# A change to a kernel

A Trainium2 kernel in raw Bass. Each change is traced through the code before it is run; then its result is given, and at the end why.

## The inputs

The reference program's inputs, by name, type and shape:

~~~text
x: float32 [8, 256, 256]
ctx_1024: float32 [8, 256, 256]
mask_1x1xSxS2_ik0: int32 [1, 1, 256, 256]
L0_xattn_Wq: float32 [256, 256]
L0_xattn_bq: float32 [256]
L0_xattn_Wk: float32 [256, 256]
L0_xattn_bk: float32 [256]
L0_xattn_Wv: float32 [256, 256]
L0_xattn_bv: float32 [256]
L0_xattn_Wo: float32 [256, 256]
L0_xattn_bo: float32 [256]
L0_ffn_gate_w: float32 [256, 8]
L0_ffn_w1: float32 [8, 256, 512]
L0_ffn_b1: float32 [8, 512]
L0_ffn_ln1_g: float32 [8, 512]
L0_ffn_ln1_b: float32 [8, 512]
L0_ffn_w2: float32 [8, 512, 256]
L0_ffn_b2: float32 [8, 256]
L0_ffn_ln_g: float32 [256]
L0_ffn_ln_b: float32 [256]
L1_xattn_Wq: float32 [256, 256]
L1_xattn_Wk: float32 [256, 256]
L1_xattn_Wv: float32 [256, 256]
L1_xattn_Wu: float32 [256, 256]
L1_xattn_bu: float32 [256]
L1_ffn_wg: float32 [32, 256]
L1_ffn_w1: float32 [32, 256, 256]
L1_ffn_w2: float32 [32, 256, 256]
L1_ffn_w3: float32 [32, 256, 256]
L1_ffn_sw1: float32 [256, 256]
L1_ffn_sw2: float32 [256, 256]
L1_ffn_sw3: float32 [256, 256]
~~~

## The kernel

This version passes the check below. Parts that the changes do not touch are left out, as marked.

~~~python
import numpy as np
import concourse.bass as bass
from concourse import mybir
from contextlib import ExitStack
fp32 = mybir.dt.float32
fp32r = mybir.dt.float32r
bf16 = mybir.dt.bfloat16
int32 = mybir.dt.int32
ALU = mybir.AluOpType
ACT = mybir.ActivationFunctionType
AX = mybir.AxisListType
P = 128
B, S, D = 8, 256, 256
N = B * S
NT = N // P
TB = S // P
KT = D // P
H, DH = 16, 16
# ... lines 19 to 39 left out
class Program:
# ... lines 41 to 52 left out
    def pool_dma_sem(self, name):
        return self.lasting.enter_context(self.nc.semaphore(name))
# ... lines 55 to 77 left out
    def sb(self, name, shape, dtype):
        size = int(np.prod(shape[1:])) * (2 if dtype == bf16 else 4)
        at = self.top
        self.top = (at + size + 31) // 32 * 32
        assert self.top <= self.limit, (name, self.top)
        return self.nc.alloc_sbuf_tensor_at(name, shape, dtype, offset=at)
    def scratch(self, name, shape, dtype):
        return self.nc.dram_tensor(name, shape, dtype, kind="Internal").ap()
# ... lines 86 to 94 left out
def load_constants(p):
# ... lines 96 to 107 left out
    c["identb"] = p.sb("identb", [P, P], bf16)
    c["mask_qk"] = p.sb("mask_qk", [P, TB, S], bf16)
# ... lines 110 to 116 left out
    with nc.Block() as block:
# ... lines 118 to 124 left out
        def _(pool):
            nc.gpsimd.memset(c["ident"][:], 0.0).then_inc(ident_zero, 1)
            nc.gpsimd.memset(c["identb"][:], 0.0).then_inc(ident_zero, 1)
            nc.gpsimd.memset(c["zero_row"][:], 0.0).then_inc(made, 1)
            pool.wait_ge(ident_zero, 2)
            for n in ("ident", "identb"):
# ... lines 131 to 137 left out
class KeysAndValues:
    STORES = 3 * 16
    def __init__(self, p, c, l):
# ... lines 141 to 146 left out
        self.ps_k = [self.psum.enter_context(nc.psum_tensor(f"ps_k{l}{u}", [P, KT, S], fp32)) for u in (0, 1)]
# ... lines 148 to 195 left out
    def high(self, act, b, u):
# ... lines 197 to 199 left out
        for m in range(KT):
            if self.l == 0:
                ins = nc.scalar.activation(self.kk[u][:, 0, m], self.ps_k[u][:, m], ACT.Identity, bias=c["bk0"][:, m:m + 1])
            else:
                ins = nc.scalar.activation(self.kk[u][:, 0, m], self.ps_k[u][:, m], ACT.Copy)
        ins.then_inc(self.high_done, 1)
    def low(self, dve, b, u):
# ... lines 207 to 209 left out
        for m in range(KT):
            high = self.kk[u][:, 0, m].bitcast(fp32)
            if self.l == 0:
                ins = nc.vector.scalar_tensor_tensor(self.kk[u][:, 1, m], self.ps_k[u][:, m], c["bk0"][:, m:m + 1],
                                                     high, ALU.add, ALU.subtract)
            else:
                ins = nc.vector.tensor_tensor(self.kk[u][:, 1, m], self.ps_k[u][:, m], high, ALU.subtract)
        ins.then_inc(self.emptied, 1)
        dve.wait_ge(self.projected, b * 2 + 2 + 4)
        for t in range(TB):
            heads = self.ps_v[u][:, t].rearrange("p (h e) -> p h e", h=H)
            if self.l == 0:
                ins = nc.vector.tensor_tensor(self.vv[u][:, t, :, 0:DH], heads,
                                              c["bv0"][:].rearrange("p (h e) -> p h e", h=H), ALU.add)
            else:
                ins = nc.vector.tensor_copy(self.vv[u][:, t, :, 0:DH], heads)
        ins.then_inc(self.emptied, 1)
class Queries:
    def __init__(self, p, c, l):
        nc = self.nc = p.nc
        self.c, self.l, self.X = c, l, c["x"]
# ... lines 231 to 237 left out
        self.ps_t = [self.psum.enter_context(nc.psum_tensor(f"ps_xt{l}{u}", [P, KT, S], fp32)) for u in (0, 1)]
        self.ps_q = [self.psum.enter_context(nc.psum_tensor(f"ps_q{l}{u}", [P, KT, S], fp32)) for u in (0, 1)]
# ... lines 240 to 257 left out
    def norm(self, dve, b, u):
        dve.wait_ge(self.xt_done, b + 1)
        for t in range(TB):
            tile = b * TB + t
            ins = self.nc.vector.tensor_scalar(self.xn[u][:, t], self.X[:, bass.ds(tile, 1), :].rearrange("p o d -> p (o d)"),
                                               self.mv[:, bass.ds(tile, 1), 0], self.rstd[:, bass.ds(tile, 1)],
                                               ALU.subtract, ALU.mult)
        ins.then_inc(self.xn_done, 1)
    def low(self, dve, b, u):
        nc = self.nc
        dve.wait_ge(self.q_high, b + 1)
        for m in range(KT):
            high = self.qq[u][:, 0, m].bitcast(fp32)
            if self.l == 0:
                ins = nc.vector.scalar_tensor_tensor(self.qq[u][:, 1, m], self.ps_q[u][:, m], self.c["bq0"][:, m:m + 1],
                                                     high, ALU.add, ALU.subtract)
            else:
                ins = nc.vector.tensor_tensor(self.qq[u][:, 1, m], self.ps_q[u][:, m], high, ALU.subtract)
        ins.then_inc(self.q_low, 1)
# ... lines 277 to 305 left out
    def high(self, act, b, u):
# ... lines 307 to 309 left out
        for m in range(KT):
            if self.l == 0:
                ins = nc.scalar.activation(self.qq[u][:, 0, m], self.ps_q[u][:, m], ACT.Identity, bias=self.c["bq0"][:, m:m + 1])
            else:
                ins = nc.scalar.activation(self.qq[u][:, 0, m], self.ps_q[u][:, m], ACT.Copy)
        ins.then_inc(self.q_high, 1)
# ... lines 316 to 325 left out
def first_projections(p, c):
# ... lines 327 to 329 left out
    c["bv0"] = p.sb("bv0", [P, D], fp32)
    raw_w = {w: p.sb(f"{w}_in", [P, KT, D], fp32) for w in ("wq0", "wk1", "wq1")}
    ordered = p.sem("wk0_ordered")
    q_loaded, rest_loaded, scaled = p.sem("q_weights_loaded"), p.sem("constants_loaded"), p.sem("constants_scaled")
    kv, q = KeysAndValues(p, c, 0), Queries(p, c, 0)
    p.top = start
    x_stats = p.sem("x_stats_done")
    with nc.Block() as block:
        @block.sync
        def _(sp):
            sp.dma_start(c["bv0"][:], across_partitions(d["bv0"], D)).then_inc(c["kv_loaded"], 16)
            in_steps(sp, B, [(0, on(sp, kv.load)), (2, on(sp, kv.store)), (3, on(sp, q.store))])
            kv.end(sp)
            q.end(sp)
        @block.gpsimd
        def _(pool):
            q.invert(pool, 1, range(NT))
        @block.tensor
        def _(pe):
            kv.begin_pe(pe)
            q.begin_pe(pe)
            pe.wait_ge(c["kv_loaded"], KV_LOADS)
            pe.wait_ge(ordered, 1)
            in_steps(pe, B, [(0, on(pe, kv.project)), (0, on(pe, q.transposes)), (1, on(pe, q.project))])
        @block.scalar
        def _(act):
            kv.begin_act(act)
            q.begin_act(act)
            act.dma_start(raw_w["wq0"][:], d["wq0"]).then_inc(q_loaded, 16)
            load_by_element(act, c["bq0"], d["bq0"], q_loaded)
            act.dma_start(raw[:, 0], d["mask_qk"]).then_inc(rest_loaded, 16)
            act.dma_start(raw[:, 1], d["mask_kq"]).then_inc(rest_loaded, 16)
            for w in ("wo0", "wk1", "wv1", "wq1", "wo1"):
                act.dma_start((raw_w[w] if w in raw_w else c[w])[:], d[w]).then_inc(rest_loaded, 16)
            for n in ("bo0", "bo1"):
                act.dma_start(c[n][:], across_partitions(d[n], D)).then_inc(rest_loaded, 16)
            act.wait_ge(c["wk0_loaded"], 16)
            nc.scalar.activation(by_head(c["wk0"]), by_element(c["wk0_in"]), ACT.Copy).then_inc(ordered, 1)
            act.wait_ge(c["kv_loaded"], KV_LOADS)
            in_steps(act, B, [(0, on(act, kv.high)), (0, on(act, q.copy)), (1, on(act, q.high))])
        @block.vector
        def _(dve):
            kv.begin_dve(dve)
            q.begin_dve(dve)
            dve.wait_ge(c["x_loaded"], 16)
            for t in range(NT):
                nc.vector.bn_stats(c["stats"][:, t], c["x"][:, t]).then_inc(x_stats, 1)
            dve.wait_ge(x_stats, NT)
            q.aggregate(dve, range(NT))
            dve.wait_ge(q_loaded, 16 + HM * 16)
            nc.vector.tensor_scalar(by_head(c["wq0"]), by_element(raw_w["wq0"]), DH ** -0.5, None, ALU.mult).then_inc(scaled, 1)
            nc.vector.tensor_scalar(c["bq0"][:], c["bq0"][:], DH ** -0.5, None, ALU.mult).then_inc(scaled, 1)
            dve.wait_ge(scaled, 2)
            dve.wait_ge(q.rstd_done, 1)
            in_steps(dve, B, [(0, on(dve, q.norm)), (0, on(dve, kv.low)), (2, on(dve, q.low))])
            dve.wait_ge(rest_loaded, 16 * 9)
            for n, m in enumerate(("mask_qk", "mask_kq")):
                nc.vector.tensor_scalar(c[m][:], raw[:, n], 0, NEG, ALU.is_equal, ALU.mult).then_inc(scaled, 1)
            nc.vector.tensor_scalar(by_head(c["wq1"]), by_element(raw_w["wq1"]), D ** -0.5, None, ALU.mult).then_inc(scaled, 1)
            nc.vector.tensor_copy(by_head(c["wk1"]), by_element(raw_w["wk1"])).then_inc(scaled, 1)
            dve.wait_ge(scaled, 6)
    q.psum.close()
    kv.psum.close()
def attention(p, c, l, R, fill):
    nc = p.nc
    masked = l == 0
    in_rows = l in ROWS_OF_MAXIMA
    HH = H // 2
    assert HH == HM
    start = p.top
    KS = [p.sb(f"k_stack{l}{u}", [STACK, H, S], fp32r) for u in (0, 1)]
    QS = [p.sb(f"q_stack{l}{u}", [STACK, H, S], fp32r) for u in (0, 1)]
    V = [p.sb(f"v{l}{u}", [P, TB, H, HV], fp32) for u in (0, 1)]
    NMAX = [p.sb(f"neg_max{l}{u}", [P, TB, H], fp32) for u in (0, 1)]
    if in_rows:
        MT = p.sb(f"neg_max_t{l}", [HH, 2, 2, S], fp32r)
    else:
        NM2 = p.sb(f"neg_max_parts{l}", [P, 2, TB, 2, HH], fp32)
        MT = p.sb(f"neg_max_t{l}", [P, 2, S], fp32r)
        SEL = p.sb(f"one_head{l}", [P, HH, P], fp32r)
# ... lines 410 to 415 stand in the diff
    p.top = start
    psum = ExitStack()
    ps_s = [psum.enter_context(nc.psum_tensor(f"ps_s{l}{u}", [P, TB, S], fp32)) for u in (0, 1)]
    ps_p = [psum.enter_context(nc.psum_tensor(f"ps_p{l}{u}", [P, TB, S], fp32)) for u in (0, 1)]
    ps_v = psum.enter_context(nc.psum_tensor(f"ps_vt{l}", [P, 512], fp32))
    ps_o = psum.enter_context(nc.psum_tensor(f"ps_o{l}", [P, TB, 512], fp32))
    ps_m = psum.enter_context(nc.psum_tensor(f"ps_m{l}", [P, 512], fp32))
    ps_y = ps_o[:, 0].rearrange("p (t d) -> p t d", t=TB)
    X = c["x"]
    first_set, stacks_set = p.sem(f"first_stacks_set{l}"), p.sem(f"stacks_set{l}")
    loaded = [[p.sem(f"kqv_loaded{l}{u}{part}") for part in (0, 1)] for u in (0, 1)]
    scored = p.sem(f"scored{l}")
    reduced = p.sem(f"max_reduced{l}")
    max_turned = p.sem(f"max_turned{l}")
    max_split = p.sem(f"max_split{l}")
    max_copied, maxima_set = p.sem(f"max_copied{l}"), p.sem(f"maxima_set{l}")
    max_loaded = [p.sem(f"max_loaded{l}{part}") for part in (0, 1)]
    shifted = p.sem(f"scores_shifted{l}")
    probs_done = p.sem(f"probs_done{l}")
    mixed = p.sem(f"values_mixed{l}")
    o_scaled, o_turned, ot_copied = p.sem(f"o_scaled{l}"), p.sem(f"o_turned{l}"), p.sem(f"ot_copied{l}")
    vt_copied, vt_turned = p.sem(f"vt_copied{l}"), p.sem(f"vt_turned{l}")
    y_done, x_added, bias_added = p.sem(f"y_done{l}"), p.sem(f"x_added{l}"), p.sem(f"bias_added{l}")
    v_loaded = [p.sem(f"v_loaded{l}{u}") for u in (0, 1)]
    LOADS = 6 * 16
    G = H // HQ
    UNITS = (2, 1, 2, 1, 2, 1, 1, 1, 1, 1, 1, 1, 1, 0, 0, 0)
    TURN_MAXIMA = {9: 0, 15: 1}
    assert sum(UNITS) == H and sum(UNITS[:8]) >= HH
    TURN_MIXED = {11: 0, 13: 1, 15: 2}
    MIX_LAST, TURN_LAST, NORMALISE, TURN_O, COPY_O, PROJECT, ADD = 1, 2, 3, 6, 7, 8, 9
    R_TURN, R_COPY, R_LOGITS, R_EXP, R_NORM, R_COUNT = 0, 1, 2, 4, 14, 13
    R_CHOOSE = {5: (0,), 6: (1,), 7: (2,), 8: (3, 4), 9: (5,), 10: (6,), 11: (7,), 12: (8,), 13: (9,)}
    R_PLACE = {13: (0,), 14: (1,), 15: (2, 3)}
    def units(h):
        return range(sum(UNITS[:h]), sum(UNITS[:h + 1]))
    def exists(b, ahead):
        return not isinstance(b, int) or 0 <= b + ahead < B
    def each_batch(engine, f):
        f(0, 0)
        f(1, 1)
        with engine.Fori(0, B // 2 - 2) as i:
            f(i * 2 + 2, 0)
            f(i * 2 + 3, 1)
        f(B - 2, 0)
        f(B - 1, 1)
    with nc.Block() as block:
        @block.gpsimd
        def _(pool):
            nc.gpsimd.memset(QS[0][32:64].bitcast(fp32), 0.0).then_inc(first_set, 1)
            nc.gpsimd.memset(QS[0][ROW_PAD:STACK].bitcast(fp32), 0.0).then_inc(first_set, 1)
            nc.gpsimd.memset(KS[0][ROW_PAD:STACK].bitcast(fp32), 1.0).then_inc(first_set, 1)
            nc.gpsimd.memset(QS[1][32:64].bitcast(fp32), 0.0).then_inc(stacks_set, 1)
            nc.gpsimd.memset(QS[1][ROW_PAD:STACK].bitcast(fp32), 0.0).then_inc(stacks_set, 1)
            nc.gpsimd.memset(KS[1][32:64].bitcast(fp32), 0.0).then_inc(stacks_set, 1)
            nc.gpsimd.memset(KS[1][ROW_PAD:STACK].bitcast(fp32), 1.0).then_inc(stacks_set, 1)
            pool.wait_ge(first_set, 4)
            pool.wait_ge(stacks_set, 4)
            R.begin_pool(pool)
            def batch(b, u):
                if exists(b, -2) and l == 1:
                    R.keep_turned(pool, b - 2)
                if exists(b, 0):
                    for t in range(TB):
                        at = X[:, bass.ds(b * TB + t, 1), :].rearrange("p o d -> p (o d)")
                        nc.gpsimd.tensor_tensor(at, at, c[f"bo{l}"][:], ALU.add).then_inc(bias_added, 1)
                if exists(b, -1):
                    R.invert(pool, b - 1)
                    if l == 0:
                        R.keep_xn(pool, b - 1, 1 - u)
                if exists(b, -2) and l == 1:
                    R.scatter(pool, b - 2, u)
            each_batch(pool, batch)
            batch(B, 0)
            if l == 1:
                R.keep_turned(pool, B - 1)
                pool.wait_ge(R.xt_kept, B + 1)
            else:
                pool.wait_ge(R.xn_kept, B + 2)
        @block.sync
        def _(sp):
            def load(b, u, part):
                if exists(b, -2):
                    sp.wait_ge(shifted, (b - 2) * H + (part + 1) * HH)
                heads = slice(part * HH, (part + 1) * HH)
                for name, buf, parts in (("kd", KS[u], (0, 1, 0)), ("qd", QS[u], (0, 0, 1))):
                    for row, hl in enumerate(parts):
                        src = c[f"{name}{l}"][hl, bass.ds(b, 1), part].rearrange("o (e h) t -> (o e) (h t)", h=HH)
                        sp.dma_start(buf[row * DH:(row + 1) * DH, heads].rearrange("e h t -> e (h t)").bitcast(fp32), src)\
                            .then_inc(loaded[u][part], 16)
            def load_v(b, u):
                sp.wait_ge(mixed, b * H + H)
                sp.dma_start(V[u][:].rearrange("p t h e -> p (t h e)"),
                             c[f"vd{l}"][bass.ds(b, 1)].rearrange("o p e -> p (o e)")).then_inc(v_loaded[u], 16)
            def maxima(b, u, part):
                sp.wait_ge(max_split, b * 4 + part * 2 + 2)
                for low in (0, 1):
                    sp.dma_start(QS[u][ROW_MAX + low:ROW_MAX + low + 1, part * HH:(part + 1) * HH].bitcast(fp32),
                                 MT[:, part, low].bitcast(fp32)).then_inc(max_loaded[part], 16)
            sp.dma_start(R.gate[:], p.dram[f"m{l}_gate_w"]).then_inc(R.gate_loaded, 16)
            sp.wait_ge(first_set, 4)
            load(0, 0, 0)
            load(0, 0, 1)
            load_v(0, 0)
            sp.wait_ge(stacks_set, 4)
            load(1, 1, 0)
            if in_rows:
                maxima(0, 0, 0)
                maxima(0, 0, 1)
            def batch(b, u):
                if exists(b, 1):
                    load(b + 1, 1 - u, 1)
                if in_rows and exists(b, -1):
                    maxima(b, u, 1)
                if exists(b, 1):
                    load_v(b + 1, 1 - u)
                if fill:
                    fill(sp, b)
                if exists(b, 2):
                    load(b + 2, u, 0)
                if in_rows and exists(b, 1):
                    maxima(b + 1, 1 - u, 0)
            each_batch(sp, batch)
            if fill:
                sp.wait_ge(c["filled"], B * c["FILLS"] * 16)
        @block.tensor
        def _(pe):
            pe.sem_inc(mixed, 2 * H)
            pe.sem_inc(vt_turned, 2)
            def score(b, u, n):
                if n % HH == 0:
# ... lines 547 to 558 stand in the diff
                    pe.wait_ge(reduced, b * H + (part + 1) * HH + 2)
                else:
                    pe.wait_ge(max_split, b * 4 + part * 2 + 2)
                for qt in range(TB):
                    if in_rows:
                        last = nc.tensor.transpose(ps_m[0:HH, qt * P:(qt + 1) * P], NMAX[u][:, qt, part * HH:(part + 1) * HH],
                                                   c["ident"][:])
                    else:
                        last = nc.tensor.transpose(ps_m[0:2 * HH, qt * P:(qt + 1) * P],
                                                   NM2[:, part, qt].rearrange("p a h -> p (a h)"), c["ident"][:])
                last.then_inc(max_turned, 1)
            def shift(b, u, h):
                pe.wait_ge(probs_done, b * H + h + 1)
                bank = ps_p[h % 2]
                if masked:
                    nc.tensor.matmul(bank[:].rearrange("p t k -> p (t k)"), c["identb"][:],
                                     c["mask_kq"][:].rearrange("p t k -> p (t k)"), start=True, stop=False)
                if not in_rows:
                    nc.tensor.matmul(bank[:], SEL[:, h % HH], MT[:, h // HH].unsqueeze(1).broadcast_to([P, TB, S]),
                                     start=not masked, stop=False)
                rows = STACK if in_rows else ROW_PAD + 1
                for kt in range(TB):
                    last = nc.tensor.matmul(bank[:, kt], KS[u][0:rows, h, kt * P:(kt + 1) * P], QS[u][0:rows, h],
                                            start=in_rows and not masked, stop=not masked and in_rows or kt == TB - 1)
                last.then_inc(shifted, 1)
            def maxima_taken(b, part):
                if in_rows:
                    pe.wait_ge(max_split, b * 4 + part * 2 + 2)
                else:
                    pe.wait_ge(max_copied, b * 2 + part + 1)
            def mix(b, u, g):
                pe.wait_ge(probs_done, b * H + (g + 1) * HQ + 2)
                pe.wait_ge(vt_copied, b * G + g + 1)
                if g == 0:
                    pe.wait_ge(v_loaded[u], (use_of(b, u) + 1) * 16)
                for kt in range(TB):
                    for j in range(HQ):
                        h = g * HQ + j
                        last = nc.tensor.matmul(ps_v[j * HV:(j + 1) * HV, 0:S], V[u][:, kt, h], PT[:, h % NP, kt],
                                                start=kt == 0, stop=kt == TB - 1)
                last.then_inc(mixed, HQ)
            def turn_mixed(b, g):
                pe.wait_ge(vt_copied, b * G + g + 2)
                if g == 0:
                    pe.wait_ge(o_scaled, b + 1)
                    pe.wait_ge(x_added, b + 1)
                for qt in range(TB):
                    last = nc.tensor.transpose(ps_o[:, qt, g * P:(g + 1) * P], VT[:, g % 2, qt * P:(qt + 1) * P], c["ident"][:])
                last.then_inc(vt_turned, 1)
            def turn_o(b):
                pe.wait_ge(o_scaled, b + 2)
                if isinstance(b, int) and b == 0:
                    maxima_taken(b + 1, 0)
                for k in range(KT):
                    for t in range(TB):
                        last = nc.tensor.transpose(ps_m[:, k * S + t * P:k * S + (t + 1) * P], O[:, t, k * P:(k + 1) * P],
                                                   c["ident"][:])
                last.then_inc(o_turned, 1)
            def project(b):
                pe.wait_ge(ot_copied, b + 1)
                for t in range(TB):
                    for k in range(KT):
                        last = nc.tensor.matmul(ps_y[:, t], OT[:, k, t * P:(t + 1) * P], c[f"wo{l}"][:, k],
                                                start=k == 0, stop=k == KT - 1)
                last.then_inc(y_done, 1)
            R.begin_pe(pe)
            for n in range(HH):
                score(0, 0, n)
            turn_maxima(0, 0, 0)
            for n in range(HH, H):
                score(0, 0, n)
            maxima_taken(0, 0)
            turn_maxima(0, 0, 1)
            pe.wait_ge(stacks_set, 4)
            if not in_rows:
                pe.wait_ge(maxima_set, 2)
            def batch(b, u):
                for h in range(H):
                    if h % HH == 0:
                        if in_rows:
                            pe.wait_ge(max_loaded[h // HH], b * 32 + 32)
                        else:
                            pe.wait_ge(max_copied, b * 2 + h // HH + 1)
                    shift(b, u, h)
                    if exists(b, 1):
                        for n in units(h):
                            score(b + 1, 1 - u, n)
                    if h % HQ == MIX_LAST:
                        if h > MIX_LAST:
                            mix(b, u, h // HQ - 1)
                        elif exists(b, -1):
                            mix(b - 1, 1 - u, G - 1)
                    if exists(b, -2):
                        if h == R_TURN:
                            maxima_taken(b, 1)
                            R.turn(pe, b - 2, u, ps_m)
                        if h == R_LOGITS:
                            R.logits(pe, b - 2, ps_m)
                        if h == R_COUNT:
                            if exists(b, 1):
                                maxima_taken(b + 1, 0)
                            R.count(pe, b - 2, ps_m)
                    if exists(b, -1):
                        if h == TURN_LAST:
                            turn_mixed(b - 1, G - 1)
                        if h == TURN_O:
                            if exists(b, -2):
                                pe.wait_ge(R.exp_done, b * TB)
                            turn_o(b - 1)
                        if h == PROJECT:
                            project(b - 1)
                    if exists(b, 1) and h in TURN_MAXIMA:
                        if TURN_MAXIMA[h] == 1 and exists(b, -2):
                            pe.wait_ge(R.places_read, b)
                        turn_maxima(b + 1, 1 - u, TURN_MAXIMA[h])
                    if h in TURN_MIXED:
                        turn_mixed(b, TURN_MIXED[h])
            each_batch(pe, batch)
            mix(B - 1, (B - 1) % 2, G - 1)
            turn_mixed(B - 1, G - 1)
            R.turn(pe, B - 2, 0, ps_m)
            R.logits(pe, B - 2, ps_m)
            pe.wait_ge(R.exp_done, B * TB)
            turn_o(B - 1)
            project(B - 1)
            R.count(pe, B - 2, ps_m)
            R.turn(pe, B - 1, 1, ps_m)
            R.logits(pe, B - 1, ps_m)
            pe.wait_ge(R.exp_done, (B + 1) * TB)
            R.count(pe, B - 1, ps_m)
        @block.vector
        def _(dve):
            dve.sem_inc(reduced, 2)
            dve.sem_inc(o_scaled, 1)
# ... lines 693 to 699 stand in the diff
                    dve.wait_ge(max_loaded[part], b * 32)
                rows = ps_m[0:HH, 0:S]
                nc.vector.tensor_copy(MT[:, part, 0], rows).then_inc(max_split, 1)
                dve.wait_ge(max_split, b * 4 + part * 2 + 1)
                nc.vector.tensor_tensor(MT[:, part, 1], rows, MT[:, part, 0].bitcast(fp32), ALU.subtract).then_inc(max_split, 1)
            def split_maxima(b, u, part):
                dve.wait_ge(reduced, b * H + (part + 1) * HH + 2)
                if exists(b, -1):
                    dve.wait_ge(max_turned, b * 2 + part - 1)
                maxima = NMAX[u][:, :, part * HH:(part + 1) * HH]
                high = NM2[:, part, :, 0]
                nc.vector.tensor_copy(high.bitcast(fp32r), maxima).then_inc(max_split, 1)
                dve.wait_ge(max_split, b * 4 + part * 2 + 1)
                nc.vector.tensor_tensor(NM2[:, part, :, 1].bitcast(fp32r), maxima, high, ALU.subtract).then_inc(max_split, 1)
            sums = ps_o[:].rearrange("p t (h e) -> p t h e", h=H)
            def invert(b):
                dve.wait_ge(vt_turned, (b + 1) * G + 2)
                nc.vector.reciprocal(RINV[:], sums[:, :, :, DH]).then_inc(rinv_done, 1)
            def normalise(b, t):
                dve.wait_ge(rinv_done, b + 1)
                ins = nc.vector.tensor_tensor(O[:, t].rearrange("p (h e) -> p h e", h=H), sums[:, t, :, 0:DH],
                                              RINV[:, t].unsqueeze(2).broadcast_to([P, H, DH]), ALU.mult)
                if t == TB - 1:
                    ins.then_inc(o_scaled, 1)
            def add(b):
                dve.wait_ge(bias_added, b * TB + TB)
                dve.wait_ge(y_done, b + 1)
                at = X[:, bass.ds(b * TB, TB), :]
                nc.vector.tensor_tensor(at, ps_y[:], at, ALU.add).then_inc(x_added, 1)
            def stats(b, t):
                dve.wait_ge(x_added, b + 2)
                R.stats(dve, b, t)
            rinv_done = p.sem(f"rinv_done{l}")
            R.begin_dve(dve)
            nc.vector.memset(KS[0][32:64].bitcast(fp32), 0.0).then_inc(first_set, 1)
            if not in_rows:
                nc.vector.tensor_tensor(SEL[:], c["ident"][:, 0:HH].unsqueeze(2).broadcast_to([P, HH, P]),
                                        c["ident"][:, HH:2 * HH].unsqueeze(2).broadcast_to([P, HH, P]), ALU.add)\
                    .then_inc(maxima_set, 1)
                nc.vector.memset(MT[:].bitcast(fp32), 0.0).then_inc(maxima_set, 1)
            for part in (0, 1):
                for n in range(HH):
                    reduce(0, 0, part * HH + n)
                if in_rows:
                    split_turned(0, part)
                else:
                    split_maxima(0, 0, part)
            def batch(b, u):
                for h in range(H):
                    parts = list(R_CHOOSE.get(h, ())) if exists(b, -2) else []
                    if exists(b, 1):
                        if in_rows and h in TURN_MAXIMA:
                            split_turned(b + 1, TURN_MAXIMA[h])
                        for n in units(h):
                            reduce(b + 1, 1 - u, n)
                            if not in_rows and n % HH == HH - 1:
                                split_maxima(b + 1, 1 - u, n // HH)
                            if parts:
                                R.choose(dve, b - 2, parts.pop(0))
                    for part in parts:
                        R.choose(dve, b - 2, part)
                    if exists(b, -1):
                        if h == NORMALISE:
                            invert(b - 1)
                        if h > NORMALISE and h - NORMALISE <= TB:
                            normalise(b - 1, h - NORMALISE - 1)
                        if h == ADD:
                            add(b - 1)
                        if h > ADD + 1 and h - ADD - 1 <= TB:
                            stats(b - 1, h - ADD - 2)
                        if h == R_NORM - 1:
                            R.aggregate(dve, b - 1)
                    if exists(b, -2):
                        if h == R_EXP - 1:
                            R.top(dve, b - 2, ps_m)
                    if exists(b, -1) and h == R_NORM:
                        R.norm(dve, b - 1, 1 - u)
                    if exists(b, -2):
                        for part in R_PLACE.get(h, ()):
                            R.place(dve, b - 2, u, ps_m, part)
# ... lines 780 to 865 left out
    c["before"] = p.sb("before", [P, P], bf16)
# ... lines 867 to 892 left out
class Routing:
    def __init__(self, p, c, l, E, K):
        nc = p.nc
        self.nc, self.c, self.l, self.E, self.K = nc, c, l, E, K
        self.X = c["x"]
# ... lines 898 to 970 left out
    def stats(self, dve, r, t):
        nc = self.nc
        nc.vector.memset(self.hold[:, t:t + 1], 0.0)
        nc.vector.bn_stats(self.st[:, t], self.X[:, bass.ds(r * TB + t, 1), :].rearrange("p o d -> p (o d)"))\
# ... lines 975 to 989 left out
    def norm(self, dve, r, u):
# ... lines 991 to 994 left out
        for t in range(TB):
            ins = nc.vector.tensor_scalar(self.xn[u][:, t], self.X[:, bass.ds(r * TB + t, 1), :].rearrange("p o d -> p (o d)"),
                                          self.mv[:, t, 0:1], self.rs[:, t:t + 1], ALU.subtract, ALU.mult)
        ins.then_inc(self.xn_done, 1)
# ... lines 999 to 1001 left out
    def turn(self, pe, r, u, bank):
        pe.wait_ge(self.xn_done, r + 2)
        pe.wait_ge(self.places_read, r + 1)
        for t in range(TB):
            for k in range(KT):
                last = self.nc.tensor.transpose(bank[:, k * S + t * P:k * S + (t + 1) * P], self.xn[u][:, t, k * P:(k + 1) * P],
                                                self.c["ident"][:])
        last.then_inc(self.xt_turned, 1)
    def copy_turned(self, act, r, bank):
# ... lines 1011 to 1014 left out
        self.nc.scalar.activation(self.xnt[:].rearrange("p k t -> p (k t)"), bank[:], ACT.Copy).then_inc(self.xt_copied, 1)
# ... lines 1016 to 1018 left out
    def logits(self, pe, r, bank):
        pe.wait_ge(self.xt_copied, r + 1)
        for t in range(TB):
            for k in range(KT):
                last = self.nc.tensor.matmul(bank[:, t * self.E:(t + 1) * self.E], self.xnt[:, k, t * P:(t + 1) * P],
                                             self.gate[:, k], start=k == 0, stop=k == KT - 1)
        last.then_inc(self.logits_done, 1)
    def top(self, dve, r, bank):
        dve.wait_ge(self.logits_done, r + 2)
        dve.wait_ge(self.exp_done, r * TB + TB)
        self.nc.vector.tensor_reduce(self.ntop[:], bank[:, 0:TB * self.E].rearrange("p (t e) -> p t e", t=TB), AX.X, ALU.max,
                                     negate=True).then_inc(self.top_done, 1)
    def exp(self, act, r, bank):
        act.wait_ge(self.top_done, r + 1)
        act.wait_ge(self.step, (r + 1) * self.STEPS)
        for t in range(TB):
            self.nc.scalar.activation(self.ex[:, t], bank[:, t * self.E:(t + 1) * self.E], ACT.Exp,
                                      bias=self.ntop[:, t:t + 1]).then_inc(self.exp_done, 1)
    def chain(self, dve, r):
        def then(ins):
            ins.then_inc(self.step, 1)
# ... lines 1040 to 1043 left out
    def choose(self, dve, r, part):
# ... lines 1045 to 1053 left out
        if part == 0:
            dve.wait_ge(self.exp_done, r * TB + 2 * TB)
            then(nc.vector.tensor_reduce(total[:], self.ex[:], AX.X, ALU.add))
            ready()
            then(nc.vector.reciprocal(total[:], total[:]))
        if part == 1:
            ready()
            then(nc.vector.tensor_tensor(prob[:], self.ex[:], total[:].unsqueeze(2).broadcast_to([P, TB, E]), ALU.mult))
            if self.l == 1:
                ready()
                then(nc.vector.tensor_reduce(self.gmax[:], prob[:].rearrange("p t (g e) -> p t g e", g=G1), AX.X, ALU.max))
        if part == 2 and self.l == 1:
            ready()
            nc.vector.memset(self.hold[:, 3:4], 0.0)
            for t in range(TB):
                ins = nc.vector.max(self.g8[:, t], self.gmax[:, t])
            then(ins)
            ready()
            nc.vector.memset(self.hold[:, 4:5], 0.0)
            for t in range(TB):
                ins = nc.vector.max_index(self.gidx[:, t], self.g8[:, t], self.gmax[:, t])
            then(ins)
        if part == 3 and self.l == 1:
# ... lines 1077 to 1079 left out
            for t in range(TB):
                ins = nc.vector.tensor_tensor(self.same[:, t], self.gidxf[:, t, 0:LG1].unsqueeze(1).broadcast_to([P, G1, LG1]),
                                              self.c["count"][:, 0:G1].unsqueeze(2).broadcast_to([P, G1, LG1]), ALU.is_equal)
            then(ins)
        if part == 4 and self.l == 1:
            ready()
            then(nc.vector.tensor_reduce(self.keep[:], self.same[:], AX.X, ALU.add))
# ... lines 1087 to 1093 left out
        if part == 6:
            ready()
            nc.vector.memset(self.hold[:, 5:6], 0.0)
            for t in range(TB):
                ins = nc.vector.max(self.w8[:, t], source[:, t])
            then(ins)
            ready()
            nc.vector.memset(self.hold[:, 6:7], 0.0)
            for t in range(TB):
                ins = nc.vector.max_index(self.idx[:, t], self.w8[:, t], source[:, t])
            then(ins)
# ... lines 1105 to 1111 left out
        if part == 8:
            ready()
            with nc.allow_low_precision(reason="the sums are 0 or 1"):
                nc.vector.tensor_reduce(self.M[:].rearrange("p t e -> p (t e)"), self.hot[:].rearrange("p k t e -> p (t e) k"),
                                        AX.X, ALU.add).then_inc(self.chosen, 1)
            then(nc.vector.tensor_reduce(total[:], self.w8[:, :, 0:K], AX.X, ALU.add))
# ... lines 1118 to 1127 left out
    def count(self, pe, r, bank):
        nc, E = self.nc, self.E
        pe.wait_ge(self.chosen, r + 1)
        nc.tensor.matmul(bank[:, 0:TB * E], self.c["before"][:], self.M[:].rearrange("p t e -> p (t e)"), start=True, stop=False)
        for t in range(TB - 1):
            nc.tensor.matmul(bank[:, (t + 1) * E:TB * E].rearrange("p (t e) -> p t e", e=E), self.c["ones"][:],
                             self.M[:, t:t + 1].broadcast_to([P, TB - 1 - t, E]), start=False, stop=t == TB - 2)
        for t in range(TB):
            last = nc.tensor.matmul(bank[:, TB * E:(TB + 1) * E], self.c["ones"][:], self.M[:, t], start=t == 0, stop=t == TB - 1)
        last.then_inc(self.counted, 1)
    def place(self, dve, r, u, bank, part):
# ... lines 1139 to 1141 left out
        if part == 0:
# ... lines 1143 to 1145 left out
            then(nc.vector.tensor_tensor(self.where[:], bank[:, 0:TB * E].rearrange("p (t e) -> p t e", t=TB),
                                         self.carry[:].unsqueeze(1).broadcast_to([P, TB, E]), ALU.add))
            ready()
            nc.vector.tensor_tensor(self.carry[:], self.carry[:], bank[:, TB * E:(TB + 1) * E], ALU.add)\
                .then_inc(self.places_read, 1)
        if part == 1:
# ... lines 1152 to 1156 left out
            if self.l == 0:
                nc.vector.tensor_reduce(self.POS[:, :, at], self.picked[:], AX.X, ALU.add)
                for k in range(K):
                    ins = nc.vector.tensor_copy(self.HOT[:, k, at], self.hot[:, k])
                then(ins)
            else:
                then(nc.vector.tensor_reduce(self.pos[:], self.picked[:], AX.X, ALU.add))
# ... lines 1164 to 1190 left out
def place_first(p, c):
    nc = p.nc
    E, K = E0, K0
    SLOT = c["slot"] = p.sb("slot0", [P, K, NT], int32)
# ... lines 1195 to 1216 left out
    with nc.Block() as block:
# ... lines 1218 to 1244 left out
        def _(dve):
            done = [0]
            def then(ins):
                ins.then_inc(step, 1)
# ... lines 1249 to 1260 left out
            then(nc.vector.tensor_reduce(slotf[:], picked[:], AX.X, ALU.add))
# ... lines 1262 to 1265 left out
            then(nc.vector.tensor_reduce(te[:], past[:], AX.X, ALU.add))
# ... lines 1267 to 1280 left out
def experts_first(p, c):
# ... lines 1282 to 1298 left out
    ps_x, ps_h, ps_t, ps_y = ([psum.enter_context(nc.psum_tensor(f"ps_m0{n}{u}", [P, 512], fp32)) for u in (0, 1)]
# ... lines 1300 to 1308 left out
    with nc.Block() as block:
# ... lines 1310 to 1353 left out
        def _(act):
# ... lines 1355 to 1360 left out
            def gelu(j, u):
# ... lines 1362 to 1364 left out
                for k in range(HT0):
                    ins = nc.scalar.activation(ht[u % 2][:, k], ps_t[u % 2][:, k * P:(k + 1) * P], ACT.Gelu,
                                               scale=LN[:, 0, bass.ds(e, 1), k], bias=LN[:, 1, bass.ds(e, 1), k])
                ins.then_inc(h_gelu, 1)
# ... lines 1369 to 1411 left out
def combine_first(p, c):
    nc = p.nc
    X, XN, W, SLOT = c["x"], c["xn"], c["weight"], c["slot"]
# ... lines 1415 to 1434 left out
    with nc.Block() as block:
# ... lines 1436 to 1470 left out
        def _(dve):
# ... lines 1472 to 1496 left out
            def add(t):
                dve.wait_ge(scaled, t + 1)
                nc.vector.tensor_tensor(f[t % NF][:], f[t % NF][:], X[:, t], ALU.add).then_inc(added, 1)
            def shift(t):
                dve.wait_ge(added, t + 1)
                nc.vector.tensor_tensor(X[:, t], f[t % NF][:], gb[1][:], ALU.add).then_inc(done, 1)
            def new_stats(t):
                dve.wait_ge(done, t + 1)
                nc.vector.bn_stats(c["stats"][:, t], X[:, t]).then_inc(done_stats, 1)
# ... lines 1506 to 1712 left out
def combine_second(p, c, F):
    nc = p.nc
    X, XNT, W, SLOT = c["x"], c["xnt"], c["weight"], c["slot_read"]
# ... lines 1716 to 1722 left out
    with nc.Block() as block:
        @block.sync
        def _(sp):
            for t in range(NT):
                sp.wait_ge(added, K1 * (t + 1))
                sp.dma_start(out[t], X[:, t]).then_inc(done, 16)
# ... lines 1729 to 1748 left out
        def _(dve):
            def add_shared(b):
                dve.wait_ge(F.down_made, E1 + b + 1 + F.NB)
                at = X[:, b * TB:(b + 1) * TB]
                nc.vector.tensor_tensor(at, F.ps_y[:, 0].rearrange("p (t d) -> p t d", t=TB), at, ALU.add).then_inc(F.y_copied, 1)
                dve.wait_ge(F.y_copied, E1 + b + 3)
            def add_chosen(t):
                dve.wait_ge(gathered[t % NB], 16 * K1 * (t // NB + 1))
                for k in range(K1):
                    nc.vector.scalar_tensor_tensor(X[:, t], yk[t % NB][:, k], W[:, k, t:t + 1], X[:, t], ALU.mult, ALU.add)\
# ... lines 1759 to 1816 left out
def laid_out(inputs):
# ... lines 1818 to 1823 left out
    a["mask_qk"] = mask.reshape(TB, P, S).transpose(1, 0, 2)
# ... lines 1825 to 1849 left out
~~~

## The check

Each version is built for the chip and then run in the instruction-level simulator with its race detector on. The run must end, and the outputs must be finite and agree with the reference within bounds. A version can fail by a data race, a semaphore race, a deadlock, NaN or inf, wrong values, a read of memory that it has not written, or a refusal by the build. The simulator fills memory that was never written with NaN and refuses most reads of bytes that still belong to an earlier tile.

## Change 1, to the kernel above

~~~diff
--- before.py
+++ after.py
@@ -410,6 +410,8 @@
     NP = 2 * HQ
     PT = p.sb(f"probs{l}", [P, NP, TB, S], fp32)
     VT = p.sb(f"mixed_t{l}", [P, 2, S], fp32)
+    SUM = p.sb(f"masked_score{l}", [P, 2, TB, S], bf16)
+    HOLD = p.sb(f"s_hold{l}", [1, 2], fp32)
     RINV = p.sb(f"rinv{l}", [P, TB, H], fp32)
     O = p.sb(f"attn{l}", [P, TB, D], fp32)
     OT = p.sb(f"attn_t{l}", [P, KT, S], fp32)
@@ -547,12 +549,9 @@
                     pe.wait_ge(loaded[u][n // HH], (use_of(b, u) + 1) * LOADS)
                 pe.wait_ge(reduced, b * H + n + 1)
                 bank = ps_s[n % 2]
-                if masked:
-                    nc.tensor.matmul(bank[:].rearrange("p t k -> p (t k)"), c["identb"][:],
-                                     c["mask_qk"][:].rearrange("p t k -> p (t k)"), start=True, stop=False)
                 for qt in range(TB):
                     last = nc.tensor.matmul(bank[:, qt], QS[u][0:ROW_PAD + 1, n, qt * P:(qt + 1) * P], KS[u][0:ROW_PAD + 1, n],
-                                            start=not masked, stop=not masked or qt == TB - 1)
+                                            start=True, stop=True)
                 last.then_inc(scored, 1)
             def turn_maxima(b, u, part):
                 if in_rows:
@@ -693,7 +692,15 @@
             dve.sem_inc(x_added, 1)
             def reduce(b, u, n):
                 dve.wait_ge(scored, b * H + n + 1)
-                nc.vector.tensor_reduce(NMAX[u][:, :, n], ps_s[n % 2][:], AX.X, ALU.max, negate=True).then_inc(reduced, 1)
+                if masked:
+                    nc.vector.memset(HOLD[:, n % 2:n % 2 + 1], 0.0)
+                if masked:
+                    for qt in range(TB):
+                        ins = nc.vector.tensor_tensor_reduce(SUM[:, n % 2, qt], ps_s[n % 2][:, qt], c["mask_qk"][:, qt], -1.0, 3.0e38, ALU.add, ALU.min,
+                                                             NMAX[u][:, qt, n:n + 1])
+                    ins.then_inc(reduced, 1)
+                else:
+                    nc.vector.tensor_reduce(NMAX[u][:, :, n], ps_s[n % 2][:], AX.X, ALU.max, negate=True).then_inc(reduced, 1)
             def split_turned(b, part):
                 dve.wait_ge(max_turned, b * 2 + part + 1)
                 if exists(b, -1):
~~~

### Trace

1. The diff, hunk by hunk.
- Hunk 1 adds `SUM`, `[P, 2, TB, S]` bf16, and `HOLD`, `[1, 2]` fp32, between `VT` and `RINV`, for both layers.
- Hunk 2 removes the `identb` x `mask_qk` matmul from `score`, and gives each of the two score matmuls into `ps_s[n % 2]` `start=True, stop=True`.
- Hunk 3, for `masked` (l == 0) only, replaces the single `tensor_reduce` by a memset of one `HOLD` column and two `tensor_tensor_reduce` instructions. They read `ps_s[n % 2][:, qt]` and `c["mask_qk"][:, qt]`, and write `SUM[:, n % 2, qt]` and `NMAX[u][:, qt, n:n + 1]`. The increment of `reduced` moves to the second one. Layer 1 keeps its line.

2. Space. `SUM` takes 2 * 2 * 256 * 2 = 2048 bytes per partition. `HOLD` takes 8, rounded to 32, so later buffers move up by 2080 bytes. Each start stays a multiple of 32. `assert self.top <= self.limit` decides whether this fits, but the limit and some allocations are left out, so the total cannot be formed. `p.top = start` follows the allocations, so other phases reuse the area only after this one. The growth is small against `PT` alone, at 8 * 2 * 256 * 4 = 16384 bytes.

3. The removed matmul and the flags. One `ps_s` tensor is 2 * 256 * 4 = 2048 bytes, a full bank. The matmul for qt = 0 writes columns 0 to 255 with a start, and the one for qt = 1 writes columns 256 to 511 with another. Does the second start damage the first half? The Trainium skill's PSUM page says a first matmul clears the written-bits over the bank and leaves data alone. Nothing accumulates later onto columns 0 to 255 for this head, because each half is one matmul. The first result remains readable, and no bit from an earlier head can add to either half. For l == 1 both flags evaluate to what they were.

4. Waits lost with the removed block. The block carried no wait or increment. `pe.wait_ge(reduced, b * H + n + 1)` and the load waits stand ahead of the remaining matmuls, and `last.then_inc(scored, 1)` still hangs on the qt = 1 matmul. `identb` is still used in `shift`. The mask for probabilities, `mask_kq`, is still added there.

5. Is the mask written before its new reader, and in the right layout? `first_projections` writes `c[m][:]` for `mask_qk` on the vector engine with `then_inc(scaled, 1)`, and the block ends with `dve.wait_ge(scaled, 6)`. The six increments are two for `wq0` and `bq0`, two for the masks, and two for `wq1` and `wk1`. The attention block begins later. The layout is `[P, TB, S]` with `mask.reshape(TB, P, S).transpose(1, 0, 2)`: partition is the query within a tile, then query tile, then key. `ps_s[:, qt]` has the queries of tile qt on partitions and keys on columns, since `QS` is the stationary operand. The identity matmul added the same element at the same place, so indexing agrees.

6. Arithmetic. The operands are scale -1.0, initial value 3.0e38, `ALU.add` and `ALU.min`. Read as (score + mask) * -1 reduced by min, the result is min(-(s + m)) = -max(s + m), which equals the old `negate=True` maximum. Could the initial value survive? It is finite in fp32 and each row needs only one smaller element; an unmasked score gives an ordinary number. Might the bf16 `SUM` degrade the result? `SUM` has no reader. The maximum goes to fp32 `NMAX`. Even a rounded maximum would shift numerator and denominator alike, as `RINV` is the reciprocal of the sum column `DH`.

7. Operand rules. Each instruction has one PSUM tensor and one SBUF tensor, which meets the PSUM page's limit of one PSUM tensor input for VectorE. Outputs are in SBUF, so the 4-byte PSUM write rule is not met. All inputs and outputs start at partition 0, so the two-quadrant hazard does not arise. The shapes are `[128, 256]` for both inputs and `SUM`, and `[128, 1]` for the accumulator. Is bf16 output a low-precision accumulation? The accumulated value is fp32 and its operation is a minimum. The Trainium skill does not say how the builder treats this instruction; the printed lines show no conflict.

8. PSUM handoff, with real numbers. `dve.sem_inc(reduced, 2)` seeds the counter. For b = 0, n = 0, PE waits for 1 and n = 1 waits for 2, both met by the seed. For n = 2, PE waits for 3, which needs reduce 0 finished. The increment sits on the qt = 1 instruction, and the vector queue is strict FIFO, so the qt = 0 read of the same bank came earlier. A middle trip, b = 3, n = 5: PE waits for 54, meaning 52 real reductions, numbers 0 to 51. Number 51 is b = 3, n = 3, the previous user of bank 1. The last, b = 7, n = 15: PE waits for 128, meaning 126 reductions, through number 125, again the previous user. No bank is shared in flight.

9. Reuse of `SUM`. Reduce 0 writes half 0, reduce 1 half 1, and reduce 2 half 0 again. Reduce 2 waits for `scored` 3. PE raises that after waiting for `reduced` 3, hence after reduce 0. The write-after-write is ordered through semaphores, not only by the queue. H = 16 is even, so the parity carries over a batch boundary, including inside `Fori`. The qt = 0 and qt = 1 slices are disjoint.

10. `HOLD`. The memset follows `dve.wait_ge(scored, ...)`. Column 0 is rewritten at n = 2, after the increment of reduce 0, which stands behind the earlier memset in the queue. Nobody reads `HOLD`. Does the memset feed the reduction? It shares no bytes with it, so no read-after-write gap exists. A wait at the queue head precedes both following instructions.

11. `NMAX` readers. `turn_maxima` in rows waits for `reduced` at b * H + (part + 1) * HH + 2: for b = 0, part 0, that is 10, meaning all eight reductions and both qt columns. `split_maxima` waits for the same count before its vector read. The accumulator writes for n = 7 at qt = 0 precede the incrementing instruction. Could a rewrite by `reduce(b + 1, 1 - u, n)` overtake a transpose for b - 1? The path that ordered the old reduction is intact: the wait on `scored` for that n comes from PE, whose transposes for b - 1 were queued long before and complete in program order. If maxima are split instead, that earlier vector read is followed by `max_split` and the PE wait on it.

12. Deadlock. One increment of `reduced` per head remains, 128 in all plus 2, and one of `scored` per head. No new wait exists, so no count changes.

13. Weighing. The riskiest new access is the two-instruction read of `ps_s[n % 2]` with one increment. It is closed by `ins.then_inc(reduced, 1)` on the last instruction together with `pe.wait_ge(reduced, b * H + n + 1)`. What remains open is the unseen space limit and the builder's acceptance of the fused instruction. No fault follows from the printed lines, so the forecast is a pass.

Verdict before the run: it passes the check (chance of passing: 80 in 100).

### Result

The version passed the check. It also gave the right result on a Trainium2 chip.

## Why change 1 passed

A near version failed with a data race:

~~~text
RaceCondition: Single-core race (core 0)
WRITE(masked_score0_816) without proper synchronization with prior op WRITE(masked_score0_816) which is DVE instruction #112, but this WRITE is only synchronized with DVE instructions through #111.
[cut]
~~~

From that version to this one:

~~~diff
--- before.py
+++ after.py
@@ -411,5 +411,6 @@
     PT = p.sb(f"probs{l}", [P, NP, TB, S], fp32)
     VT = p.sb(f"mixed_t{l}", [P, 2, S], fp32)
-    SUM = p.sb(f"masked_score{l}", [P, S], bf16)
+    SUM = p.sb(f"masked_score{l}", [P, 2, TB, S], bf16)
+    HOLD = p.sb(f"s_hold{l}", [1, 2], fp32)
     RINV = p.sb(f"rinv{l}", [P, TB, H], fp32)
     O = p.sb(f"attn{l}", [P, TB, D], fp32)
@@ -693,6 +694,8 @@
                 dve.wait_ge(scored, b * H + n + 1)
                 if masked:
+                    nc.vector.memset(HOLD[:, n % 2:n % 2 + 1], 0.0)
+                if masked:
                     for qt in range(TB):
-                        ins = nc.vector.tensor_tensor_reduce(SUM[:], ps_s[n % 2][:, qt], c["mask_qk"][:, qt], -1.0, 3.0e38, ALU.add, ALU.min,
+                        ins = nc.vector.tensor_tensor_reduce(SUM[:, n % 2, qt], ps_s[n % 2][:, qt], c["mask_qk"][:, qt], -1.0, 3.0e38, ALU.add, ALU.min,
                                                              NMAX[u][:, qt, n:n + 1])
                     ins.then_inc(reduced, 1)
~~~

The easiest place to break was the discarded output `SUM`. The two fused instructions of one `reduce` run back to back on the vector engine with no semaphore between them.

In the near version both wrote `SUM[:]`, one `[P, S]` buffer. The message names a write to `masked_score0_816` not synchronized with DVE instruction #112, only through #111. The likely pair is qt = 0 followed by qt = 1, since nothing waits between them; it does not matter that nobody reads the buffer. The deciding rule comes from the message: queue order alone does not order two writes of the same bytes on the vector engine.

Here `SUM[:, n % 2, qt]` gives each instruction its own slice. The `qt` index separates the pair inside a head. The `n % 2` index covers reduces 0 and 1, which the seed of 2 on `reduced` lets PE feed freely. Reduce 2 reuses half 0 only after `scored` reaches 3, which PE raises after `pe.wait_ge(reduced, b * H + n + 1)` has seen 3, hence after reduce 0.

The two `NMAX[u][:, qt, n:n + 1]` columns are disjoint. Whether the added `HOLD` memset is needed is not run separately, and its columns are reused through the same semaphore chain.

The trace in hindsight. The forecast was right. Step 9 decided it: it finds the qt slices disjoint and orders reduce 2 behind reduce 0 through `reduced` and `scored`. Step 8's counts (54, 52, 51, 128, 126, 125) recount correctly, as do step 2's bytes and step 11's 10. Step 13 names the shared `ps_s` read as riskiest, whereas the near run shows the hazard was the `SUM` writes, which step 9 had closed. Steps 2 and 7 left the unseen space limit and the builder's acceptance of the fused instruction open; the result settles both, and the chip result supports the operand order and sign read in step 6.

To carry over. When one vector instruction is split into several with a discarded output, check that each writes its own bytes of that output or that a wait or an explicit drain stands between them, and that a semaphore chain or an explicit drain stands before each reuse, even if nobody reads it.
